# A change to a kernel

A Trainium2 kernel in raw Bass. Each change is traced through the code before it is run; then its result is given, and at the end why.

## The inputs

From the reference program:

~~~python
kernel_name = 'mk_prb_d1_jaxref_r8_bfec6f'
_drawn_inputs = setup_inputs
def setup_inputs(seed: int=0):
    np.random.seed(seed)
    _w = jnp.asarray
    def _L0_attn_setup():
        import jax, jax.numpy as jnp
        import numpy as np
        HEAD_NUM = 16
        NEG_BIG = 1000000.0
        key = jax.random.key(seed)
        ks = jax.random.split(key, 5)
        E = 128
        B, S = (1, 512)
        x = jax.random.normal(ks[0], (B, S, E), dtype=jnp.float32)
        W1 = jax.random.normal(ks[1], (E, 3 * E), dtype=jnp.float32) * (1.0 / np.sqrt(E))
        b1 = jax.random.normal(ks[2], (3 * E,), dtype=jnp.float32) * 0.02
        Wp = jax.random.normal(ks[3], (E, E), dtype=jnp.float32) * (1.0 / np.sqrt(E))
        bp = jax.random.normal(ks[4], (E,), dtype=jnp.float32) * 0.02
        return {'x': x, 'W1': W1, 'b1': b1, 'Wp': Wp, 'bp': bp}
    _L0_attn_in = _L0_attn_setup()
    def _L0_ffn_setup():
        import jax, jax.numpy as jnp
        import numpy as np
        TOP_K = 2
        def _ffn(x, gw, uw, dw):
            return jax.nn.silu(x @ gw.T) * (x @ uw.T) @ dw.T
        key = jax.random.key(seed)
        ks = jax.random.split(key, 8)
        w = lambda k, shape: jax.random.normal(k, shape, jnp.float32) * 0.02
        return dict(x=jax.random.normal(ks[0], (4, 256, 128), jnp.float32), gate_w=w(ks[1], (8, 128)), expert_gate=w(ks[2], (8, 352, 128)), expert_up=w(ks[3], (8, 352, 128)), expert_down=w(ks[4], (8, 128, 352)), shared_gate=w(ks[5], (352, 128)), shared_up=w(ks[6], (352, 128)), shared_down=w(ks[7], (128, 352)))
    _L0_ffn_in = _L0_ffn_setup()
    _d = {'L0_attn_x': _L0_attn_in['x'], 'L0_attn_W1': _L0_attn_in['W1'], 'L0_attn_b1': _L0_attn_in['b1'], 'L0_attn_Wp': _L0_attn_in['Wp'], 'L0_attn_bp': _L0_attn_in['bp'], 'L0_ffn_gate_w': _L0_ffn_in['gate_w'], 'L0_ffn_expert_gate': _L0_ffn_in['expert_gate'], 'L0_ffn_expert_up': _L0_ffn_in['expert_up'], 'L0_ffn_expert_down': _L0_ffn_in['expert_down'], 'L0_ffn_shared_gate': _L0_ffn_in['shared_gate'], 'L0_ffn_shared_up': _L0_ffn_in['shared_up'], 'L0_ffn_shared_down': _L0_ffn_in['shared_down']}
    _x0 = _d['L0_attn_x']
    _d['L0_attn_x'] = jax.random.normal(jax.random.fold_in(jax.random.key(seed), 1), (8, 512, 128), dtype=_x0.dtype)
    del _x0
    return _d
def setup_inputs(seed=0):
    import zlib
    import numpy as np
    out = dict(_drawn_inputs(seed))
    spreads = {}
    factors = {'L0_attn_b1': 17.328,
     'L0_attn_bp': 15.961,
     'L0_ffn_gate_w': 8.0,
     'L0_ffn_expert_gate': 8.0,
     'L0_ffn_expert_up': 8.0,
     'L0_ffn_expert_down': 8.0,
     'L0_ffn_shared_gate': 5.959,
     'L0_ffn_shared_up': 5.908,
     'L0_ffn_shared_down': 5.937}
    for name, (base, spread) in spreads.items():
        noise = np.random.default_rng([zlib.crc32(name.encode()), seed]).standard_normal(out[name].shape)
        drawn = base * np.exp(spread * noise) if base else spread * noise
        out[name] = jnp.asarray(drawn.astype(out[name].dtype))
    for name, factor in factors.items():
        out[name] = (out[name] * factor).astype(out[name].dtype)
    return out
~~~

## The kernel

This version passes the check below. Parts that the changes do not touch are left out, as marked.

~~~python
from contextlib import ExitStack
import concourse.bass as bass
from concourse import mybir
F32 = mybir.dt.float32
F32R = mybir.dt.float32r
BF16 = mybir.dt.bfloat16
I32 = mybir.dt.int32
U32 = mybir.dt.uint32
ALU = mybir.AluOpType
ACT = mybir.ActivationFunctionType
AX = mybir.AxisListType
P = 128
E = 128
B, S = 8, 512
T = B * S
H = 16
D = E // H
NB = S // P
NT = T // P
HG = 4
NG = H // HG
NX = 8
F = 352
FC = 3
FR = F - 2 * P
NTILE = 2 * T // P + NX
SLOTS = NTILE * P
ER = E + 1
NPAIR = NTILE // 2
PR = 2 * P
NOWHERE = 4
SCALE = float(D) ** -0.5
EPS = 1e-5
NEG = -1.0e30
NU = 11
ST_KB = [0, 0, 0, 0, 1, 1, 1, 1, 2, 2, 3]
ST_HEADS = [[0], [1], [2], [3], [0], [1], [2], [3], [0, 1], [2, 3], [0, 1, 2, 3]]
MX_QB = [0, 1, 1, 2, 2, 2, 2, 3, 3, 3, 3]
MX_HEADS = [[0, 1, 2, 3], [0, 1], [2, 3], [0], [1], [2], [3], [0], [1], [2], [3]]
UB = NG * NU
AHEAD = NU + 6
AV_UNITS = [4, 8, 10, 11]
PRIME_AO, PRIME_T, PRIME_F, PRIME_ATOUT, PRIME_A = 1, 2, 1, 1, 1
PRIME_HID, PRIME_HIDT, PRIME_Y = 1, 2, 3
def attention_moe_kernel(nc, x, w_qkv, b_qkv, w_out, b_out, gate_w, e_gu, e_down, s_gu, s_down, out):
    x_tok = x.rearrange("b s e -> (b s) e")
    out_tok = out.rearrange("b s e -> (b s) e")
    q_rows = nc.dram_tensor("q_rows", [H, 3 * D, S], F32, kind="Internal").ap()
    k_rows = nc.dram_tensor("k_rows", [H, 3 * D, S], F32, kind="Internal").ap()
    sorted_x = nc.dram_tensor("sorted_x", [SLOTS, ER], F32, kind="Internal").ap()
    y_tok = nc.dram_tensor("y_tok", [NOWHERE + 2 * T, E], F32, kind="Internal").ap()
    att_T = nc.dram_tensor("att_T", [B, E, S], F32, kind="Internal").ap()
    with ExitStack() as ctx:
        def sb(name, shape, dt=F32, stack=ctx):
            return stack.enter_context(nc.sbuf_tensor(name, shape, dt))
        def ps(name, shape, stack=ctx):
            return stack.enter_context(nc.psum_tensor(name, shape, F32))
        def sem(name):
            return ctx.enter_context(nc.semaphore(name))
# ... lines 60 to 62 left out
        before = sb("before", [P, P], BF16)
# ... lines 64 to 78 left out
        columns = sb("columns", [1, NPAIR + 2, 4], I32)
        lg = sb("lg", [P, NT, NX])
        bn = sb("bn", [P, NT, 6])
        mv = sb("mv", [P, NT, 2])
# ... lines 83 to 91 left out
        def batch_buffers(i):
            q_bd[i] = sb(f"q_bd{i}", [P, H, S], F32R, attn)
            k_st[i] = sb(f"k_st{i}", [P, NG, S], F32R, attn)
            v32[i] = sb(f"v32_{i}", [P, NB, H, 32], F32, attn)
# ... lines 96 to 127 left out
        inv_sum = sb("inv_sum", [P, NB * HG], F32, attn)
        first = ExitStack()
        x_all = sb("x_all", [P, NT, E], F32, first)
        first.close()
        probs = sb("probs", [P, NU, S], F32, attn)
        attn.close()
# ... lines 134 to 168 left out
        ffn.close()
        bank = [ps(f"bank{i}", [P, S]) for i in range(8)]
        st_bank, mx_bank, av_bank = [bank[0], bank[1], bank[4]], bank[2:4], bank[5]
        first_mx_bank = [bank[2], bank[3], bank[4]]
        row_bank, proj_bank = bank[6], bank[7]
        x_ld = [sem(f"x_ld{i}") for i in range(4)]
        ones_ld = [sem(f"ones_ld{i}") for i in range(2)]
# ... lines 176 to 182 left out
        vec_p, stat1, o_half = sem("vec_p"), sem("stat1"), sem("o_half")
        xn_done, xT_done, xnT_done = sem("xn_done"), sem("xT_done"), sem("xnT_done")
        lg_done, lg_kept = sem("lg_done"), sem("lg_kept")
        vec = sem("vec")
        z_ready, e_ready, hot_ready, count_done, counts_kept, base_ready, routed = (
# ... lines 188 to 211 left out
        def half(b, par, n):
            if isinstance(b, int):
                return (b + n) // 2
            return b[1] + (par + n) // 2
        def at(b, par):
            return b if isinstance(b, int) else 2 * b[1] + par
        def shift(t, par, d):
            if isinstance(t, int):
                return t + d, (t + d) % 2
            return ("r", t[1] + (par + d) // 2), (par + d) % 2
        def qkv_bank(b, c):
            return row_bank if isinstance(b, int) and b == 0 and c == 1 else proj_bank
        def sums_of(b, par):
            return o_last if isinstance(b, int) and b == B - 1 else o_sb[par]
        def res_bank_of(b):
            return bank[0] if isinstance(b, int) and b == B - 1 else bank[6]
        def held(engine, value):
            return value if isinstance(value, int) else engine.snap(value)
        def loads_of(t):
            return t.rearrange("(g j) r t -> j r g t", j=HG)
# ... lines 232 to 241 left out
            def constant_rows(par):
                for g in range(NG):
                    sp.dma_start(k_st[par][P - 1:P, g, :].bitcast(F32), one_row[:]).then_inc(ones_ld[par], 16)
# ... lines 245 to 262 left out
            def max_row_in(b, par, g):
                n = at(b, par)
                sp.wait_ge(m_ready, sp.snap(NG * n + g + 1))
                sp.dma_start(q_bd[par][P - 1:P, HG * g:HG * (g + 1), :].bitcast(F32), m_row[g][:].bitcast(F32)).then_inc(m_ld[g], 16)
# ... lines 267 to 296 left out
            def attention(b, par, more, more2):
                n = at(b, par)
                nxt, _ = shift(b, par, 1)
                nxt2, _ = shift(b, par, 2)
                max_row_in(b, par, NG - 1)
                if more:
                    max_row_in(nxt, 1 - par, 0)
                if more2:
                    sp.wait_ge(qk_ld[1 - par], sp.snap(16 * 2 * HG * (half(b, par, 1) + 1)))
                    split_rows_out(nxt2, par)
                if more:
                    max_row_in(nxt, 1 - par, 1)
                if more2:
                    sp.wait_ge(st_done[NU - 1], sp.snap(NG * (n + 1)))
                    split_rows_in(nxt2, par)
                elif more:
                    expert_weights()
                if more:
                    max_row_in(nxt, 1 - par, 2)
                dst = sp.snap(n * E) if not isinstance(n, int) else n * E
                sp.wait_ge(aT_ready, sp.snap(n + 1 + PRIME_ATOUT))
                sp.dma_start(att_T.rearrange("b e s -> (b e) s")[bass.ds(dst, E), :], a_T[:]).then_inc(aT_st, 16)
# ... lines 319 to 324 left out
            def pair_rows(t, n):
                start = sp.snap(n * PR) if not isinstance(n, int) else n * PR
                return t[bass.ds(start, PR), :].rearrange("(k p) e -> p k e", p=P)
# ... lines 328 to 331 left out
            def expert_pair(t, par):
                n = at(t, par)
                sp.wait_ge(xg_tr, sp.snap(n + 1))
                sp.wait_ge(y_rows_kept, sp.snap(n + 1))
                sp.dma_start(xg[par][:], pair_rows(sorted_x, n + 2)).then_inc(xg_ld[par], 16)
# ... lines 337 to 339 left out
            def attention_in(b, par):
                n = at(b, par)
                src = n * E if isinstance(n, int) else sp.snap(n * E)
                sp.dma_start(a_in[par][:], att_T.rearrange("b e s -> (b e) s")[bass.ds(src, E), :]).then_inc(a_ld[par], 16)
            def residual_in(b, par):
                n = at(b, par)
                tok = n * S if isinstance(n, int) else sp.snap(n * S)
                sp.dma_start(x_in[par][:], x_tok[bass.ds(tok, S), :].rearrange("(n p) e -> p n e", p=P)).then_inc(r_ld[par], 16)
# ... lines 348 to 353 left out
            def last_out(b, par):
                n = at(b, par)
                tok = n * S if isinstance(n, int) else sp.snap(n * S)
                sp.wait_ge(o_sum, sp.snap(n + 1))
                sp.dma_start(out_tok[bass.ds(tok, S), :].rearrange("(n p) e -> p n e", p=P), sums_of(b, par)[:]).then_inc(o_st[par], 16)
# ... lines 359 to 378 left out
        def _(pool):
# ... lines 380 to 409 left out
            def link(ins):
                chain[0] += 1
                ins.then_inc(vec_r, 1)
                pool.wait_ge(vec_r, chain[0])
            def over_experts(out, t, op):
                link(pool.tensor_tensor(four[:], t[:, :, 0:4], t[:, :, 4:8], op))
                link(pool.tensor_tensor(two[:], four[:, :, 0:2], four[:, :, 2:4], op))
                link(pool.tensor_tensor(out, two[:, :, 0], two[:, :, 1], op))
            def mask_block(n, g, kb):
                first = ([0] + AV_UNITS)[kb]
                for u in range(first, AV_UNITS[kb]):
                    pool.wait_ge(exp_done[u], n * NG + g + 1)
                heads = len(ST_HEADS[first])
                w = S - kb * P
                diag = probs[:, first:AV_UNITS[kb], 0:heads * w].rearrange("p u (h w) -> p u h w", h=heads)[:, :, :, 0:P]
                pool.affine_select(out=diag, in_=diag, compare_op=ALU.is_ge, fill=0.0, base=0,
                                   pattern=[[0, HG // heads], [0, heads], [1, P]], channel_multiplier=-1).then_inc(masked[kb], 1)
            for kb in range(NB):
                mask_block(0, 0, kb)
            def sum_rows():
                pool.wait_ge(base_ready, 1)
                link(pool.tensor_tensor(slot[:], counts[:, 0], base_row[:, None, :].broadcast_to(each), ALU.add))
                link(pool.tensor_tensor(slot[:], slot[:], upto[:], ALU.add))
                link(pool.tensor_tensor(slot[:], slot[:], counts[:, 1], ALU.subtract))
            def choose_rows(c):
                link(pool.tensor_tensor(hot[c][:], hot[c][:], slot[:], ALU.mult))
                over_experts(slot_f[:, c, :], hot[c], ALU.add)
            def keep_slots():
                pool.tensor_copy(slot_idx[:], slot_f[:]).then_inc(routed, 1)
                pool.wait_ge(routed, 1)
                pool.wait_ge(fill_done, 32)
            def number_rows(c):
                pool.iota(xn_rows[:, :, E:ER], pattern=[[P, NT], [0, 1]], base=NOWHERE + c * T, channel_multiplier=1,
                          allow_small_or_imprecise_dtypes=True).then_inc(rows_numbered, 1)
                pool.wait_ge(rows_numbered, c + 1)
# ... lines 445 to 471 left out
                (wout_hi[:], wout_lo[:], wout[:]), (sdn_hi[:, 0:2], sdn_lo[:, 0:2], sdn[:, 0:2]),
                (sdn_hi[0:FR, 2], sdn_lo[0:FR, 2], sdn[0:FR, 2])]
            every = NPAIR // (len(splits) + 1)
            for t in range(NPAIR):
                pool.wait_ge(y_rows_kept, t + 1)
                pool.wait_ge(y_out, t + 1 + PRIME_Y)
                for k in range(2):
                    pool.indirect_dma_start(y_tok, bass.IndirectOffsetOnAxis(ap=y_rows[:, t, k:k + 1], axis=0),
                                            y_sb[t % 2][:, k, :], None).then_inc(y_st[t % 2], 16)
                if t == 0:
                    pool.wait_ge(f_done, B + PRIME_F)
                    pool.wait_ge(aT_st, 16 * (B + 1))
                    pool.wait_ge(w_late, 16 * 5)
                if t % every == 0 and t // every < len(splits):
                    hi, lo, whole = splits[t // every]
                    pool.tensor_copy(hi, whole).then_inc(shared_high, 1)
                    pool.wait_ge(shared_high, t // every + 1)
                    pool.tensor_tensor(lo, whole, hi.bitcast(F32), ALU.subtract).then_inc(shared_split, 1)
            def low_parts(b, par):
                n = at(b, par)
                for c in range(FC):
                    m = min(P, F - c * P)
                    pool.wait_ge(shid_high, FC * n + c + 1)
                    pool.tensor_tensor(s_hid_lo[par][0:m, c, :], s_hid[0:m, c, :], s_hid_hi[par][0:m, c, :].bitcast(F32),
                                       ALU.subtract).then_inc(shid_split, 1)
                pool.wait_ge(a_high, n + 1)
                pool.tensor_tensor(a_lo[par][:], a_in[par][:], a_hi[par][:].bitcast(F32), ALU.subtract).then_inc(a_split, 1)
            with pool.Fori(0, B // 2) as i:
                for par in range(2):
                    low_parts(("r", i), par)
        @block.tensor
        def _(pe):
            def project(n, c, done):
                pe.matmul(qkv_bank(n, c)[:], wqkv[:, c, :], xnT[:, bass.ds(n * S, S)], start=True, stop=True).then_inc(done, 1)
            def v_transposes(n):
                pe.wait_ge(v_biased, n + 1)
                for k in range(NB):
                    ins = pe.transpose(proj_bank[:, k * P:(k + 1) * P], vT[:, k * P:(k + 1) * P], ident[:])
                ins.then_inc(v_tr, 1)
            def max_unit(par, g, u, dst):
                qb, heads = MX_QB[u], MX_HEADS[u]
                w = (qb + 1) * P
                for i, j in enumerate(heads):
                    pe.matmul(dst[:, i * w:(i + 1) * w], q_bd[par][0:P - 1, HG * g + j, qb * P:(qb + 1) * P],
                              k_st[par][0:P - 1, g, 0:w], start=(i == 0), stop=False, skip_group_check=True)
                nh = len(heads)
                diag = dst[:, 0:nh * w].rearrange("p (h w) -> p h w", h=nh)[:, :, qb * P:w]
                pe.matmul(diag, ident_bf[:], mask_qk[:, 0:nh, :], start=False, stop=True, skip_group_check=True).then_inc(mx_done[u], 1)
            def max_transposes(g, groups):
                pe.wait_ge(red_done[NU - 1], groups)
                pe.transpose(row_bank[0:HG * NB, 0:P], neg_max[:, g].rearrange("p h n -> p (h n)"), ident[:]).then_inc(m_tr, 1)
            def score_unit(par, g, u, dst):
                kb, heads = ST_KB[u], ST_HEADS[u]
                w = S - kb * P
                nh = len(heads)
                h0 = HG * g + heads[0]
                pe.matmul(dst[:, 0:nh * w], k_st[par][:, g, kb * P:(kb + 1) * P], q_bd[par][:, h0:h0 + nh, kb * P:S],
                          start=True, stop=True).then_inc(st_done[u], 1)
            def value_bundle(par, g, kb, groups):
                pe.wait_ge(masked[kb], groups)
                for j in range(HG):
                    u, lo = [(j, 0), (4 + j, 0), (8 + j // 2, j % 2 * 2 * P), (10, j * P)][kb]
                    w = S - kb * P
                    ins = pe.matmul(av_bank[32 * j:32 * j + 32, kb * P:S], v32[par][:, kb, HG * g + j, :], probs[:, u, lo:lo + w],
                                    start=(kb == 0), stop=(kb == NB - 1), skip_group_check=True)
                ins.then_inc(av_done[kb], 1)
            def to_tokens(g):
                for k in range(NB):
                    ins = pe.transpose(row_bank[:, k * P:(k + 1) * P], av_sb[g % 2][:, k * P:(k + 1) * P], ident[:])
                ins.then_inc(t_done, 1)
            def to_features():
                for k in range(NB):
                    ins = pe.transpose(row_bank[:, k * P:(k + 1) * P], a_tok[:, k, :], ident[:])
                ins.then_inc(f_done, 1)
            def x_transposes(b):
                pe.wait_ge(xn_done, b + 1)
                if b >= 2:
                    pe.wait_ge(xnT_done, b - 1)
                for n in range(NB):
                    ins = pe.transpose(bank[b % 2][:, n * P:(n + 1) * P], xn_rows[:, b * NB + n, 0:E], ident[:])
                ins.then_inc(xT_done, 1)
            def router_block(n):
                ins = pe.matmul(lg_bank[:, n * NX:(n + 1) * NX], xnT[:, n * P:(n + 1) * P], gate[:],
                                start=(n == 0), stop=True, skip_group_check=True)
                if n == NT - 1:
                    ins.then_inc(lg_done, 1)
            def router(b):
                pe.wait_ge(xnT_done, b + 1)
                for n in range(b * NB, (b + 1) * NB):
                    router_block(n)
            def first_project(n, c):
                if n:
                    pe.wait_ge(qk_split, 2 * n + c)
                pe.wait_ge(xnT_done, n + 1)
                project(n, c, v_proj if c == 2 else qk_proj)
            lg_bank = bank[5]
            pe.wait_ge(consts, 1)
            pe.wait_ge(w_early, 48)
            x_transposes(0)
            first_project(0, 0)
            first_project(0, 1)
            x_transposes(1)
            x_transposes(2)
            x_transposes(3)
            for b in range(3):
                router(b)
            x_transposes(4)
            router(3)
            x_transposes(5)
            router(4)
            router(5)
            x_transposes(6)
            x_transposes(7)
            def count_tokens():
                pe.wait_ge(hot_ready, 1)
                pe.wait_ge(qk_split, 2 * 3)
                n = NT * NX
                chosen = hot_bf[:].rearrange("p n x -> p (n x)")
                pe.matmul(proj_bank[:, 0:n], before[:], chosen, start=True, stop=True, skip_group_check=True)
                pe.matmul(proj_bank[:, n:2 * n], ones_bf[:], chosen, start=False, stop=True, skip_group_check=True).then_inc(count_done, 1)
            pe.wait_ge(consts, 3)
            pe.wait_ge(qk_ld[0], 16 * 2 * HG)
            pe.wait_ge(ones_ld[0], 16 * NG)
            pe.wait_ge(xnT_done, B)
            def first_max_unit(v):
                g, u = divmod(v, NU)
                if v >= 3:
                    pe.wait_ge(red_done[(v - 3) % NU], (v - 3) // NU + 1)
                max_unit(0, g, u, first_mx_bank[v % 3])
                first = 6 * NB
                for n in range(first + v * (NT - first) // AHEAD, first + (v + 1) * (NT - first) // AHEAD):
                    if v < AHEAD:
                        router_block(n)
            for v in range(NU):
                first_max_unit(v)
            max_transposes(0, 1)
            for v in range(NU, AHEAD):
                first_max_unit(v)
            first_project(1, 0)
            pe.wait_ge(m_ld[0], 16)
            for u in range(NU):
                if u >= 2:
                    pe.wait_ge(exp_done[u - 2], 1)
                score_unit(0, 0, u, st_bank[(u + 1) % 2])
                for v in range(AHEAD + 3 * u, min(AHEAD + 3 * u + 3, UB)):
                    first_max_unit(v)
                if u == 3:
                    pe.wait_ge(m_ready, 1)
                    max_transposes(1, 2)
                if u == 0:
                    first_project(1, 1)
                if u == 3:
                    pe.wait_ge(qk_split, 4)
                    project(0, 2, v_proj)
                if u == 5:
                    v_transposes(0)
                if u == 7:
                    pe.wait_ge(m_ready, 2)
                    max_transposes(2, 3)
                if u == 8:
                    pe.wait_ge(v_ready, 1)
                    pe.wait_ge(lg_kept, 1)
                    value_bundle(0, 0, 0, 1)
            pe.wait_ge(m_ready, 3)
            pe.wait_ge(red_done[8], NG)
            pe.wait_ge(ones_ld[1], 16 * NG)
            g_bank, u_bank = bank[0:2], bank[2:4]
            xgT_bank, hidT_bank, y_bank = bank[4], bank[5:7], bank[7]
            def load_columns(step):
                clamped = "DVE clamps the expert before it multiplies"
                _, cols = nc.values_load_multi_w_load_instructions(
                    columns[0:1, bass.ds(step, 1), :].rearrange("o s c -> o (s c)"), engines=[mybir.EngineType.PE], min_val=0,
                    max_val=(NX - 1) * 2 * F, skip_runtime_bounds_check_because=clamped)
                return [c if k < 2 else nc.s_assert_within(c, 0, (NX - 1) * FC * E, skip_runtime_bounds_check_because=clamped)
                        for k, c in enumerate(cols)]
            def x_step(t, par):
                n = at(t, par)
                pe.wait_ge(xg_ld[par], 16 * (half(t, par, 0) + 1))
                for k in range(2):
                    ins = pe.transpose(xgT_bank[:, k * P:(k + 1) * P], xg[par][:, k, 0:E], ident[:])
                ins.then_inc(xg_tr, 1)
            def gate_up(par, cols, step):
                pe.wait_ge(xg_split, step)
                hi, lo = (w[:].rearrange("p x a f -> p (x a f)") for w in (egu_hi, egu_lo))
                for k in range(2):
                    g, u = g_bank[k][:, 0:F], u_bank[k][:, 0:F]
                    gate_cols, up_cols = bass.ds(cols[k], F), bass.ds(cols[k] + F, F)
                    pe.matmul(g, xgT_hi[par][:, k, :], hi[:, gate_cols], start=True, stop=False)
                    pe.matmul(g, xgT_hi[par][:, k, :], lo[:, gate_cols], start=False, stop=False)
                    pe.matmul(u, xgT_hi[par][:, k, :], hi[:, up_cols], start=True, stop=False)
                    pe.matmul(u, xgT_hi[par][:, k, :], lo[:, up_cols], start=False, stop=False)
                    pe.matmul(g, xgT_lo[par][:, k, :], hi[:, gate_cols], start=False, stop=True)
                    pe.matmul(u, xgT_lo[par][:, k, :], hi[:, up_cols], start=False, stop=True).then_inc(gu_done, 1)
            def down(par, cols, step):
                pe.wait_ge(hidT_done, step)
                pe.wait_ge(y_out, step)
                w = edn[:].rearrange("p x c e -> p (x c e)")
                for k in range(2):
                    for c in range(FC):
                        m = min(P, F - c * P)
                        ins = pe.matmul(y_bank[:, k * E:(k + 1) * E], hidT[par][0:m, c, k, :], w[0:m, bass.ds(cols[2 + k] + c * E, E)],
                                        start=(c == 0), stop=(c == FC - 1))
                ins.then_inc(y_done, 1)
            def hid_transposes(step):
                pe.wait_ge(hid_done, step)
                for k in range(2):
                    for c in range(FC):
                        m = min(P, F - c * P)
                        col = (c % 2 * 2 + k) * P
                        ins = pe.transpose(hidT_bank[c // 2][0:m, col:col + P], hid[:, k, c * P:c * P + m], ident[:])
                ins.then_inc(hid_tr, 1)
            def after_gate_up(t, par, has_next, has_t, has_1):
                n = at(t, par)
                step = held(pe, n + 2)
                if has_next or has_1:
                    cols = load_columns(n + 1)
                if has_next:
                    x_step(*shift(t, par, 1))
                if has_1:
                    down(1 - par, cols, step)
                if has_t:
                    hid_transposes(step)
                if has_next:
                    gate_up(1 - par, cols, step)
            def attention(b, par, more, more2):
                n = at(b, par)
                for k in range(NG):
                    g = (k + 1) % NG
                    spar = par if g else 1 - par
                    finished, scored = held(pe, n * NG + k + 1), held(pe, n * NG + k + 2)
                    before_max, with_max = held(pe, (n + 1) * NG + k), held(pe, (n + 1) * NG + k + 1)
                    for u in range(NU):
                        s = k * NU + u
                        if g or more:
                            if u == 0:
                                pe.wait_ge(m_ld[g], 16 * (n + 1 if g else n + 2))
                                if g == 0:
                                    pe.wait_ge(v_ready, n + 2)
                            if not more:
                                if s == 0:
                                    pe.wait_ge(red_done[NU - 1], B * NG)
                                if s < 4:
                                    pe.wait_ge(exp_done[NU - 1], finished)
                                else:
                                    pe.wait_ge(exp_done[(s - 4) % NU], n * NG + (s - 4) // NU + 2)
                                score_unit(spar, g, u, bank[s % 4])
                            else:
                                if u >= 3:
                                    pe.wait_ge(exp_done[u - 3], scored)
                                else:
                                    pe.wait_ge(exp_done[(9, 10, 8)[u]], finished)
                                score_unit(spar, g, u, st_bank[u % 3])
                        if more:
                            if s == 0:
                                pe.wait_ge(qk_ld[1 - par], 16 * 2 * HG * (half(b, par, 1) + 1))
                            if u >= 2:
                                pe.wait_ge(red_done[u - 2], with_max)
# ... lines 729 to 762 left out
                            if isinstance(n, int) and n == 1:
                                pe.wait_ge(counts_kept, 1)
                            project(n + 1, 2, v_proj)
                        if more and s == 8:
                            v_transposes(n + 1)
                        if more2 and s == 13:
                            pe.wait_ge(v_ready, n + 2)
                            project(n + 2, 0, qk_proj)
                        if more2 and s == 19:
                            pe.wait_ge(qk_split, 2 * (n + 2) + 1)
                            project(n + 2, 1, qk_proj)
            for b in range(2):
                attention(b, b, True, True)
            with pe.Fori(1, B // 2 - 1) as i:
                for par in range(2):
                    attention(("r", i), par, True, True)
            attention(B - 2, 0, True, False)
            attention(B - 1, 1, False, False)
            pe.wait_ge(aT_ready, B + PRIME_ATOUT)
            pe.wait_ge(edn_ld, 16 * FC)
            pe.wait_ge(w_late, 16 * 5)
            after_gate_up(0, 0, True, True, False)
            after_gate_up(1, 1, True, True, True)
            with pe.Fori(1, NPAIR // 2 - 1) as i:
                for par in range(2):
                    after_gate_up(("r", i), par, True, True, True)
            tok_bank = bank[7]
            def shared_up(t, par, chunks=range(FC)):
                n = at(t, par)
                for c in chunks:
                    m = min(P, F - c * P)
                    if not (isinstance(n, int) and n == 0):
                        pe.wait_ge(shid_done, FC * (n - 1) + c + 1)
                    tok = bass.ds(n * S, S)
                    for a in range(2):
                        dst, cols = bank[2 * c + a][0:m, :], slice(c * P, c * P + m)
                        pe.matmul(dst, sgu_hi[:, a, cols], xn_hi[:, tok], start=True, stop=False)
                        pe.matmul(dst, sgu_hi[:, a, cols], xn_lo[:, tok], start=False, stop=False)
                        ins = pe.matmul(dst, sgu_lo[:, a, cols], xn_hi[:, tok], start=False, stop=True)
                    ins.then_inc(sgu_done, 1)
            def shared_down(t, par):
                n = at(t, par)
                res_bank = res_bank_of(t)
                if not (isinstance(n, int) and n in (0, B - 1)):
                    pe.wait_ge(res_out, n)
                rows = [slice(0, min(P, F - c * P)) for c in range(FC)]
                for c, r in enumerate(rows):
                    pe.wait_ge(shid_high, FC * n + c + 1)
                    pe.matmul(res_bank[:], sdn_hi[r, c, :], s_hid_hi[par][r, c, :], start=(c == 0), stop=False)
                    pe.matmul(res_bank[:], sdn_lo[r, c, :], s_hid_hi[par][r, c, :], start=False, stop=False)
                pe.wait_ge(a_high, n + 1)
                pe.matmul(res_bank[:], wout_hi[:], a_hi[par][:], start=False, stop=False)
                pe.matmul(res_bank[:], wout_lo[:], a_hi[par][:], start=False, stop=False)
                for c, r in enumerate(rows):
                    pe.wait_ge(shid_split, FC * n + c + 1)
                    pe.matmul(res_bank[:], sdn_hi[r, c, :], s_hid_lo[par][r, c, :], start=False, stop=False)
                pe.wait_ge(a_split, n + 1)
                pe.matmul(res_bank[:], wout_hi[:], a_lo[par][:], start=False, stop=True).then_inc(res_done, 1)
            def back_to_tokens(t, par):
                n = at(t, par)
                pe.wait_ge(res_out, n + 1)
                if not (isinstance(n, int) and n == 0):
                    pe.wait_ge(o_sum, n)
                for k in range(NB):
                    ins = pe.transpose(tok_bank[:, k * P:(k + 1) * P], resT[:, k * P:(k + 1) * P], ident[:])
                ins.then_inc(o_tr, 1)
            for t in range(NPAIR - 2, NPAIR):
                after_gate_up(t, t % 2, t + 1 < NPAIR, True, True)
            pe.wait_ge(shared_split, B + 5)
            shared_up(0, 0, range(2))
            after_gate_up(NPAIR, NPAIR % 2, False, False, True)
            shared_up(0, 0, range(2, FC))
            shared_up(1, 1)
            shared_down(0, 0)
            with pe.Fori(1, B // 2) as i:
                for par in range(2):
                    shared_up(("r", i), par)
                    back_to_tokens(*shift(("r", i), par, -2))
                    shared_down(*shift(("r", i), par, -1))
            shared_down(B - 1, 1)
            back_to_tokens(B - 2, 0)
            back_to_tokens(B - 1, 1)
        @block.scalar
        def _(act):
            def split_high(n, c):
                dst, wr = ((q_hi, q_wr), (k_hi, k_wr))[c]
                act.wait_ge(qk_proj, 2 * n + c + 1)
                if not (isinstance(n, int) and n == 0):
                    act.wait_ge(wr, 48 * n)
                act.activation(dst[:], qkv_bank(n, c)[:], ACT.Identity, bias=bqkv[:, c:c + 1]).then_inc(qk_hi, 1)
            def first_std(i):
                act.wait_ge(stats, i + 1)
                q = slice(i * NT // 4, (i + 1) * NT // 4)
                act.activation(std[:, q], var[:, q], ACT.Sqrt).then_inc(std_done, 1)
            def xT_out(b):
                act.wait_ge(xT_done, b + 1)
                act.activation(xnT[:, b * S:(b + 1) * S], bank[b % 2][:], ACT.Copy).then_inc(xnT_done, 1)
            act.wait_ge(w_early, 48)
            first_std(0)
            xT_out(0)
            first_std(1)
            split_high(0, 0)
            split_high(0, 1)
            xT_out(1)
            first_std(2)
            for b in range(2, 5):
                xT_out(b)
            first_std(3)
            for b in range(5, 8):
                xT_out(b)
            act.wait_ge(lg_done, 1)
            act.activation(lg[:].rearrange("p n x -> p (n x)"), bank[5][:, 0:NT * NX], ACT.Copy).then_inc(lg_kept, 1)
            split_high(1, 0)
            split_high(1, 1)
            def exp_unit(g, u, groups, groups_before, src):
                w = (S - ST_KB[u] * P) * len(ST_HEADS[u])
                act.wait_ge(st_done[u], groups)
                if u in (0, 4, 8, 10) and groups_before is not None:
                    act.wait_ge(av_done[(0, 4, 8, 10).index(u)], groups_before)
                act.activation(probs[:, u, 0:w], src[:, 0:w], ACT.Exp, scale=SCALE).then_inc(exp_done[u], 1)
            g_bank, xgT_bank, y_bank = bank[0:2], bank[4], bank[7]
            def x_out(t, par):
                n = at(t, par)
                act.wait_ge(xg_tr, n + 1)
                if not (isinstance(n, int) and n < 2):
                    act.wait_ge(gu_done, 2 * n - 2)
                act.activation(xgT_hi[par][:].rearrange("p k m -> p (k m)"), xgT_bank[:, 0:PR], ACT.Copy).then_inc(xgT_done, 1)
            def attention(b, par, more, more2):
                n = at(b, par)
                for k in range(NG):
                    g = (k + 1) % NG
                    finished, scored = held(act, n * NG + k + 1), held(act, n * NG + k + 2)
                    for u in range(NU):
                        if g or more:
                            exp_unit(g, u, scored, finished, st_bank[u % 3] if more else bank[(k * NU + u) % 4])
                        if not more and k == NG - 1 and u == 0:
                            x_out(0, 0)
                        if u == (4 if more else 3):
                            for kb in range(NB):
                                act.wait_ge(av_done[kb], finished)
                            act.wait_ge(t_done, finished)
                            act.activation(av_sb[k % 2][:], av_bank[:], ACT.Copy).then_inc(av_out, 1)
                        s = k * NU + u
                        if isinstance(n, int) and n == 0 and s == 7:
                            act.wait_ge(z_ready, 1)
                            act.activation(prob[:], logit[:], ACT.Exp).then_inc(e_ready, 1)
                        if isinstance(n, int) and n == 0 and s == 40:
                            act.wait_ge(count_done, 1)
                            act.activation(counts[:].rearrange("p a n x -> p (a n x)"), proj_bank[:], ACT.Copy).then_inc(counts_kept, 1)
                        if more2 and s == 14:
                            split_high(n + 2, 0)
                        if more2 and s == 20:
                            split_high(n + 2, 1)
            for u in range(NU):
                exp_unit(0, u, 1, None, st_bank[(u + 1) % 2])
            for b in range(2):
                attention(b, b, True, True)
            with act.Fori(1, B // 2 - 1) as i:
                for par in range(2):
                    attention(("r", i), par, True, True)
            attention(B - 2, 0, True, False)
            attention(B - 1, 1, False, False)
            def sigmoid_part(t, par):
                n = at(t, par)
                for k in range(2):
                    act.wait_ge(gu_done, 2 * n + k + 1)
                    act.wait_ge(hid_done, n + PRIME_HID)
                    act.activation(sg[:, k, :], g_bank[k][:, 0:F], ACT.Silu).then_inc(sg_done, 1)
            def result(t, par):
                n = at(t, par)
                act.wait_ge(y_done, n + 1)
                if not (isinstance(n, int) and n < 2):
                    act.wait_ge(y_st[par], 16 * 2 * half(t, par, 0))
                act.activation(y_sb[par][:].rearrange("p k e -> p (k e)"), y_bank[:, 0:2 * E], ACT.Copy).then_inc(y_out, 1)
            def expert_step(t, par, has_t, has_next, has_1):
                if has_t:
                    sigmoid_part(t, par)
                if has_next:
                    x_out(*shift(t, par, 1))
                if has_1:
                    result(*shift(t, par, -1))
            expert_step(0, 0, True, True, False)
            expert_step(1, 1, True, True, True)
            with act.Fori(1, NPAIR // 2 - 1) as i:
                for par in range(2):
                    expert_step(("r", i), par, True, True, True)
            for t in range(NPAIR - 2, NPAIR + 1):
                expert_step(t, t % 2, t < NPAIR, t + 1 < NPAIR, True)
            def shared_sigmoid(n, c):
                m = min(P, F - c * P)
                act.wait_ge(sgu_done, FC * n + c + 1)
                if not (isinstance(n, int) and n == 0):
                    act.wait_ge(shid_done, FC * (n - 1) + c + 1)
                act.activation(s_sig[0:m, c, :], bank[2 * c][0:m, :], ACT.Silu).then_inc(ssig_done, 1)
            def hidden_high(n, par, c):
                m = min(P, F - c * P)
                act.wait_ge(shid_done, FC * n + c + 1)
                if c == 0 and not (isinstance(n, int) and n < 2):
                    act.wait_ge(res_done, n - 1)
                act.activation(s_hid_hi[par][0:m, c, :], s_hid[0:m, c, :], ACT.Copy).then_inc(shid_high, 1)
            def shared_step(t, par):
                n = at(t, par)
                shared_sigmoid(n, 0)
                for c in range(1, FC):
                    shared_sigmoid(n, c)
                    hidden_high(n, par, c - 1)
                hidden_high(n, par, FC - 1)
                act.wait_ge(a_ld[par], 16 * (half(t, par, 0) + 1))
                act.activation(a_hi[par][:], a_in[par][:], ACT.Copy).then_inc(a_high, 1)
            def result_out(t, par):
                n = at(t, par)
                act.wait_ge(res_done, n + 1)
                if not (isinstance(n, int) and n == 0):
                    act.wait_ge(o_tr, n)
                act.activation(resT[:], res_bank_of(t)[:], ACT.Identity, bias=bout[:, 0:1]).then_inc(res_out, 1)
            shared_step(0, 0)
            with act.Fori(0, B // 2 - 1) as i:
                for par in range(2):
                    shared_step(*shift(("r", i), par, 1))
                    result_out(("r", i), par)
            shared_step(B - 1, 1)
            result_out(B - 2, 0)
            result_out(B - 1, 1)
        @block.vector
        def _(dve):
            chain = [0]
            def link(ins):
                chain[0] += 1
                ins.then_inc(vec, 1)
                dve.wait_ge(vec, chain[0])
            dve.memset(one_row[:], 1.0).then_inc(ones_set, 1)
            link(dve.memset(columns[:], 0))
            for i, (s_, n_) in enumerate(((av_out, PRIME_AO), (t_done, PRIME_T), (f_done, PRIME_F), (aT_ready, PRIME_ATOUT), (aT_st, 16), (a_done, PRIME_A),
                                            (hid_done, PRIME_HID), (hidT_done, PRIME_HIDT), (y_out, PRIME_Y))):
                dve.memset(primed[:, i:i + 1], 0.0).then_inc(s_, n_)
            QT = NT // 4
            def block_stats(i):
                dve.wait_ge(x_ld[i], 16)
                for n in range(i * QT, (i + 1) * QT):
                    ins = dve.bn_stats(bn[:, n, :], x_all[:, n, :])
                ins.then_inc(stat1, 1)
            def variance(i):
                q = slice(i * QT, (i + 1) * QT)
                dve.wait_ge(stat1, i + 1)
                for n in range(i * QT, (i + 1) * QT):
                    ins = dve.bn_aggr(mv[:, n, :], bn[:, n, :])
                link(ins)
                dve.tensor_scalar(var[:, q], mv[:, q, 1], EPS, None, ALU.add).then_inc(stats, 1)
            def normal_scale(i):
                q = slice(i * QT, (i + 1) * QT)
                dve.wait_ge(std_done, i + 1)
                link(dve.reciprocal(rstd[:, q], std[:, q]))
                link(dve.scalar_tensor_tensor(out=newton[:, q], in0=rstd[:, q], scalar=-0.5, in1=rstd[:, q], op0=ALU.mult, op1=ALU.mult))
                link(dve.tensor_tensor(newton[:, q], newton[:, q], var[:, q], ALU.mult))
                link(dve.scalar_tensor_tensor(out=rstd[:, q], in0=newton[:, q], scalar=1.5, in1=rstd[:, q], op0=ALU.add, op1=ALU.mult))
            def normal_rows(b):
                for n in range(b * NB, (b + 1) * NB):
                    ins = dve.tensor_scalar(xn_rows[:, n, 0:E], x_all[:, n, :], mv[:, n, 0:1], rstd[:, n:n + 1], ALU.subtract, ALU.mult)
                ins.then_inc(xn_done, 1)
            def split_low(n, c):
                hi, lo, wr = ((q_hi, q_lo, q_wr), (k_hi, k_lo, k_wr))[c]
                dve.wait_ge(qk_hi, 2 * n + c + 1)
                if not (isinstance(n, int) and n == 0):
                    dve.wait_ge(wr, 48 * n)
                dve.scalar_tensor_tensor(out=lo[:], in0=qkv_bank(n, c)[:], scalar=bqkv[:, c:c + 1], in1=hi[:].bitcast(F32),
                                         op0=ALU.add, op1=ALU.subtract).then_inc(qk_split, 1)
            def value_bias(n):
                dve.wait_ge(v_proj, n + 1)
                if not (isinstance(n, int) and n == 0):
                    dve.wait_ge(v_tr, n)
                dve.tensor_scalar(vT[:], proj_bank[:], bqkv[:, 2:3], None, ALU.add).then_inc(v_biased, 1)
# ... lines 1034 to 1063 left out
            def route_exponents():
                dve.wait_ge(lg_kept, 1)
                link(dve.tensor_reduce(pick[:], lg[:], AX.X, ALU.max))
                dve.tensor_tensor(logit[:], lg[:], pick[:, :, None].broadcast_to(each), ALU.subtract).then_inc(z_ready, 1)
            def route_probabilities():
                dve.wait_ge(e_ready, 1)
                link(dve.tensor_reduce(pick[:], prob[:], AX.X, ALU.add))
                link(dve.reciprocal(pick[:], pick[:]))
                link(dve.tensor_tensor(prob[:], prob[:], pick[:, :, None].broadcast_to(each), ALU.mult))
            def route_best(c):
                if c == 1:
                    link(dve.scalar_tensor_tensor(out=prob[:], in0=hot[0][:], scalar=-4.0, in1=prob[:], op0=ALU.mult, op1=ALU.add))
                link(dve.tensor_reduce(best[c][:], prob[:], AX.X, ALU.max))
                link(dve.tensor_tensor(cand[:], prob[:], best[c][:, :, None].broadcast_to(each), ALU.is_equal))
# ... lines 1078 to 1083 left out
            def route_chosen():
                dve.tensor_tensor(hot_bf[:], hot[0][:], hot[1][:], ALU.add).then_inc(hot_ready, 1)
            def route_weights():
                link(dve.scalar_tensor_tensor(out=pick[:], in0=best[0][:], scalar=1e-20, in1=best[1][:], op0=ALU.add, op1=ALU.add))
                link(dve.reciprocal(pick[:], pick[:]))
                for c in range(2):
                    link(dve.tensor_tensor(topw[:, c, :], best[c][:], pick[:], ALU.mult))
            def route_blocks():
                dve.wait_ge(counts_kept, 1)
                for x in range(NX):
                    ins = dve.tensor_tensor_scan(upto[:, :, x], ones_f[:], counts[:, 1, :, x], 0.0, ALU.mult, ALU.add)
                link(ins)
# ... lines 1096 to 1115 left out
            def max_rows(n, g):
                dve.wait_ge(m_tr, n * NG + g + 1)
                if not (isinstance(n, int) and n == 0):
                    dve.wait_ge(m_ld[g], 16 * n)
                dve.tensor_copy(m_row[g][:], row_bank[0:HG * NB, 0:P]).then_inc(m_ready, 1)
# ... lines 1121 to 1131 left out
            for u in range(UB):
                reduce_unit(u // NU, u % NU, first_mx_bank[u % 3], u // NU + 1)
                if u == NU - 1:
                    max_rows(0, 0)
                if u == AHEAD - 1:
                    split_low(1, 0)
                if u == AHEAD + 2:
                    split_low(1, 1)
                if u == AHEAD + 12:
                    max_rows(0, 1)
                    value_bias(0)
                if u == AHEAD + 18:
                    value_rows(0, 0)
            max_rows(0, 2)
            def x_low(t, par):
                n = at(t, par)
                dve.wait_ge(xgT_done, n + 1)
                dve.tensor_tensor(xgT_lo[par][:].rearrange("p k m -> p (k m)"), bank[4][:, 0:PR],
                                  xgT_hi[par][:].bitcast(F32).rearrange("p k m -> p (k m)"), ALU.subtract).then_inc(xg_split, 1)
            def result_rows(t, par):
                n = at(t, par)
                dve.wait_ge(xg_ld[par], 16 * (half(t, par, 0) + 1))
                dve.tensor_tensor(y_rows[:, bass.ds(n, 1), :].rearrange("p o k -> p (o k)"), xg[par][:, :, E], nowhere[:, par], ALU.max).then_inc(y_rows_kept, 1)
# ... lines 1155 to 1160 left out
            def attention(b, par, more, more2):
                n = at(b, par)
                for k in range(NG):
                    with_max = held(dve, (n + 1) * NG + k + 1)
                    for u in range(NU):
                        s = k * NU + u
                        if more:
                            reduce_unit(k, u, mx_bank[s % 2], with_max)
                        if u == 4 and k == 0:
                            max_rows(n, NG - 1)
                        if u == 4 and k and more:
                            max_rows(n + 1, k - 1)
                        if u == 0 and not more and k == NG - 1:
                            x_low(0, 0)
                            result_rows(0, 0)
                        if u == 7:
                            normalise(n, k)
                        if u == 7 and not more and k < NG - 1:
                            for x in range(3 * k, min(3 * k + 3, NX)):
                                split_weights(x)
                        if isinstance(n, int) and n == 0:
                            if s == 2:
                                route_exponents()
                            if s == 10:
                                route_probabilities()
                            if s in (12, 20):
                                route_best(s // 20)
                            if s in (17, 23):
                                route_choice(s // 20)
                            if s == 27:
                                route_chosen()
                            if s == 31:
                                route_weights()
                        if isinstance(n, int) and n == 1:
                            if s == 2:
                                route_blocks()
                            if s == 10:
                                route_rows()
                            if s == 17:
                                route_tiles()
                        if more and s == 5:
                            value_bias(n + 1)
                        if more and s == 9:
                            value_rows(n + 1, 1 - par)
                        if more2 and s == 15:
                            split_low(n + 2, 0)
                        if more2 and s == 21:
                            split_low(n + 2, 1)
                        if u == 10 and k == NG - 1:
                            dve.wait_ge(f_done, n + 1 + PRIME_F)
                            dve.wait_ge(aT_st, 16 * (n + 1))
                            dve.tensor_copy(a_T[:], row_bank[:]).then_inc(aT_ready, 1)
# ... lines 1213 to 1218 left out
            attention(B - 1, 1, False, False)
            u_bank, hidT_bank = bank[2:4], bank[5:7]
            def hidden(t, par):
                n = at(t, par)
# ... lines 1223 to 1235 left out
            def expert_step(t, par, has_next):
                hidden(t, par)
                if has_next:
                    x_low(*shift(t, par, 1))
                hiddenT_out(t, par)
                if has_next:
                    result_rows(*shift(t, par, 1))
# ... lines 1243 to 1249 left out
            def shared_hidden(t, par):
                n = at(t, par)
                for c in range(FC):
                    m = min(P, F - c * P)
                    dve.wait_ge(ssig_done, FC * n + c + 1)
                    if not (isinstance(n, int) and n == 0):
                        dve.wait_ge(shid_split, FC * (n - 1) + c + 1)
                    dve.tensor_tensor(s_hid[0:m, c, :], s_sig[0:m, c, :], bank[2 * c + 1][0:m, :], ALU.mult).then_inc(shid_done, 1)
            def add_choices(t, par):
                n = at(t, par)
# ... lines 1260 to 1271 left out
            def add_rest(t, par):
                n = at(t, par)
                dve.wait_ge(o_half, 2 * n + 2)
                dve.wait_ge(o_tr, n + 1)
                dve.tensor_tensor(sums_of(t, par)[:], sums_of(t, par)[:], bank[7][:].rearrange("p (n e) -> p n e", e=E), ALU.add).then_inc(o_sum, 1)
            shared_hidden(0, 0)
            shared_hidden(1, 1)
# ... lines 1279 to 1287 left out
_OUTS = [((B, S, E), "float32")]
def kernel(L0_attn_x, L0_attn_W1, L0_attn_b1, L0_attn_Wp, L0_attn_bp, L0_ffn_gate_w, L0_ffn_expert_gate,
# ... lines 1290 to 1305 left out
    for name, a in laid_out.items():
        a = np.ascontiguousarray(a)
        arrays[f"in_{name}"] = a
        args[name] = nc.dram_tensor(f"in_{name}", a.shape, mybir.dt.from_np(a.dtype), kind="ExternalInput").ap()
    (shape, dtype), = _OUTS
    out = nc.dram_tensor("out_0", shape, mybir.dt.from_np(np.dtype(dtype)), kind="ExternalOutput").ap()
# ... lines 1312 to 1315 left out
~~~

## The check

Each version is built for the chip and then run in the instruction-level simulator with its race detector on. The run must end, and the outputs must be finite and agree with the reference within bounds. A version can fail by a data race, a semaphore race, a deadlock, NaN or inf, wrong values, a read of memory that it has not written, or a refusal by the build. The simulator fills memory that was never written with NaN and refuses most reads of bytes that still belong to an earlier tile.

## Change 1, to the kernel above

~~~diff
--- before.py
+++ after.py
@@ -579,7 +579,6 @@
             router(3)
             x_transposes(5)
             router(4)
-            router(5)
             x_transposes(6)
             x_transposes(7)
             def count_tokens():
@@ -592,22 +591,18 @@
             pe.wait_ge(consts, 3)
             pe.wait_ge(qk_ld[0], 16 * 2 * HG)
             pe.wait_ge(ones_ld[0], 16 * NG)
-            pe.wait_ge(xnT_done, B)
             def first_max_unit(v):
                 g, u = divmod(v, NU)
                 if v >= 3:
                     pe.wait_ge(red_done[(v - 3) % NU], (v - 3) // NU + 1)
                 max_unit(0, g, u, first_mx_bank[v % 3])
-                first = 6 * NB
-                for n in range(first + v * (NT - first) // AHEAD, first + (v + 1) * (NT - first) // AHEAD):
-                    if v < AHEAD:
-                        router_block(n)
             for v in range(NU):
                 first_max_unit(v)
             max_transposes(0, 1)
             for v in range(NU, AHEAD):
                 first_max_unit(v)
             first_project(1, 0)
+            pe.wait_ge(xnT_done, B)
             pe.wait_ge(m_ld[0], 16)
             for u in range(NU):
                 if u >= 2:
@@ -615,6 +610,9 @@
                 score_unit(0, 0, u, st_bank[(u + 1) % 2])
                 for v in range(AHEAD + 3 * u, min(AHEAD + 3 * u + 3, UB)):
                     first_max_unit(v)
+                if 1 <= u < 7:
+                    for n in range(5 * NB + 2 * (u - 1), 5 * NB + 2 * u):
+                        router_block(n)
                 if u == 3:
                     pe.wait_ge(m_ready, 1)
                     max_transposes(1, 2)
@@ -870,8 +868,6 @@
             first_std(3)
             for b in range(5, 8):
                 xT_out(b)
-            act.wait_ge(lg_done, 1)
-            act.activation(lg[:].rearrange("p n x -> p (n x)"), bank[5][:, 0:NT * NX], ACT.Copy).then_inc(lg_kept, 1)
             split_high(1, 0)
             split_high(1, 1)
             def exp_unit(g, u, groups, groups_before, src):
@@ -915,6 +911,9 @@
                             split_high(n + 2, 1)
             for u in range(NU):
                 exp_unit(0, u, 1, None, st_bank[(u + 1) % 2])
+                if u == 6:
+                    act.wait_ge(lg_done, 1)
+                    act.activation(lg[:].rearrange("p n x -> p (n x)"), bank[5][:, 0:NT * NX], ACT.Copy).then_inc(lg_kept, 1)
             for b in range(2):
                 attention(b, b, True, True)
             with act.Fori(1, B // 2 - 1) as i:
~~~

### Trace

1. Hunks, in order.
 - PE: `router(5)` is removed between `router(4)` and `x_transposes(6)` (bank 5, `xnT`, `gate`).
 - PE: `pe.wait_ge(xnT_done, B)` moves from before the first max units to after `first_project(1, 0)`. The `router_block` calls leave `first_max_unit`.
 - PE: in the score loop, for `1 <= u < 7`, two `router_block(n)` calls per trip are added.
 - ACT: the wait on `lg_done` and the copy bank 5 → `lg` (incrementing `lg_kept`) leave the place before `split_high(1, 0)`.
 - ACT: the same two lines reappear after `exp_unit(0, 6, ...)`.

2. Are all 32 blocks still written once? `router(0)` to `router(4)` give n = 0..19. The new range starts at 20 + 2(u-1): u=1 gives 20, 21; u=3 gives 24, 25; u=6 gives 30, 31. That totals 32. `if n == NT - 1` therefore increments `lg_done` once, at u=6, after every other block in PE order.

3. Is `xnT` ready for blocks 20..31? They need batches 5 to 7. `router(5)` waited for 6 in `router`; the new blocks have no wait of their own, but the moved wait `pe.wait_ge(xnT_done, B)` (8) stands before the score loop. It closes the question.

4. What did that wait also protect for the max units, which now run before it?
 - They write `first_mx_bank`, banks 2, 3, 4. The transposes use `bank[b % 2]`, banks 0 and 1, so no write meets the pending ACT copies.
 - Their operands `q_bd[0]` and `k_st[0]` are still covered by `qk_ld[0]` and `ones_ld[0]`; `consts` >= 3 remains too.
 - `max_transposes(0, 1)` writes bank 6, which `first_project(0, 1)` filled earlier. It waits on `red_done[NU - 1]`. DVE issues those reductions after `split_low(0, 1)` if that call sits in its unprinted opening; independently, `qk_ld[0]` follows the loading of the split rows. Lines of `split_rows_out` are left out. The printed `split_low` waits `qk_hi` 2, so ACT's read of bank 6 precedes as well.
 - `first_project(1, 0)` waits `qk_split` 2 and `xnT_done` 2 itself.

5. Score units write banks 1, 0, 1, ... starting with `st_bank[1]`. The last ACT reads there are `xT_out(6)` and `xT_out(7)`; the moved wait for 8 precedes `score_unit(0, 0, 0, ...)`. Closed.

6. `probs` takes the space of `x_all`, since `first.close()` comes before it. Could exp now run before DVE finished reading `x_all`? ACT issues `xT_out(7)` first, which waits `xT_done` 8, which PE reaches only after `xn_done` 8. All `normal_rows` are done by then.

7. Bank 5 accumulation: block 0 has `start=(n == 0)`, clearing the bits of the bank. The Trainium skill's PSUM page says a matmul without the flag overwrites where the bit is clear; each block has its own eight columns. No other printed write reaches bank 5 until `value_bundle(0, 0, 0, 1)` at u=8. So the widened time span leaves the values alone.

8. Can bank 5 be touched by PE and ACT together? ACT reads after `lg_done`, meaning after block 31 completes. PE's next write to it follows `pe.wait_ge(lg_kept, 1)` at u=8. Ordered both ways.

9. Deadlock, early part: ACT now reaches `split_high(1, 0)` without `lg_done`; it needs `qk_proj` 3 from `first_project(1, 0)`, which depends on max units and DVE only. `split_high(1, 1)` needs `qk_proj` 4, issued at PE u=0 after `qk_split` 3, from DVE's `split_low(1, 0)` at its u=16. No circle.

10. Deadlock, score loop. At u=2 PE waits `exp_done[0]`; ACT supplies it. At u=6 PE waits `exp_done[4]`, issues units 35, 36, 37 needing reductions 32, 33, 34, then blocks 30, 31. DVE at 29 needs `m_tr` 2, given at PE u=3, and `v_proj` 1, also u=3. Unit 29 is issued at u=4, which needs only `exp_done[2]`. `v_transposes(0)` at u=5 needs `v_biased` 1 from DVE at 29. None of these needs ACT past exp 6. ACT then waits `lg_done`, gets it, copies. PE u=7 needs `exp_done[5]`; u=8 needs `exp_done[6]` (already incremented before the copy) and `lg_kept`. `value_rows` and `reduce_unit` are partly unprinted; the forecast does not assume their content.

11. The reader of `lg`: `route_exponents` waits `lg_kept` 1 at s=2 of batch 0, and ACT's `z_ready` wait comes at s=7 of the same batch, after the prologue. Order holds.

12. The riskiest new access is ACT's late read of bank 5 just ahead of the value products; `pe.wait_ge(lg_kept, 1)` closes it. The moved `xnT_done` wait covers the new router reads and score banks. No printed line gives a fault, so a pass is forecast.

Verdict before the run: it passes the check (chance of passing: 93 in 100).

### Result

The version passed the check.

## Why change 1 passed

A near version failed with a data race:

~~~text
PsumBankConflict: PSUM bank conflict (core 0): PE WRITE(bank1) and the earlier Activation READ(bank1) both use PSUM bank 1, partitions 0-31, and nothing orders them: the earlier instruction is Activation instruction #14 and engine PE is only synchronized with Activation instructions through #12.
Prior Instruction I-7833 : ACT Activation wait:S[xT_done]>=8 out=[dt.float32@xnT_set+3584:[[4096, 128], [1, 512]]] in=[dt.float32@bank1_set:[[512, 128], [1, 512]], 0, 1, 0] func=ActivationFunctionType.Copy  update:S[xnT_done]++1
[cut]
~~~

From that version to this one:

~~~diff
--- before.py
+++ after.py
@@ -603,4 +603,5 @@
                 first_max_unit(v)
             first_project(1, 0)
+            pe.wait_ge(xnT_done, B)
             pe.wait_ge(m_ld[0], 16)
             for u in range(NU):
@@ -611,5 +612,4 @@
                     first_max_unit(v)
                 if 1 <= u < 7:
-                    pe.wait_ge(xnT_done, B)
                     for n in range(5 * NB + 2 * (u - 1), 5 * NB + 2 * u):
                         router_block(n)
~~~

The weak spot is the delayed `pe.wait_ge(xnT_done, B)`. The first score unit writes `st_bank[(0 + 1) % 2]`, which is bank 1, and the second writes bank 0. ACT's last copies out of those banks are `xT_out(7)` and `xT_out(6)`. Only the wait for 8 orders `xT_out(7)` before PE's bank 1 write at u=0, and in this version it stands before the score loop.

The near version put that wait inside `if 1 <= u < 7:`, which comes after `score_unit` in a trip and is skipped at u=0. Its message names ACT instruction #14, waiting `xT_done` >= 8 and reading bank 1: that is `xT_out(7)`. Counting ACT's printed prologue, #12 is `xT_out(5)`. `x_transposes(7)` waits for `xnT_done` 6, so PE was synchronized only that far. The unordered PE write is likely `score_unit(0, 0, 0, ...)`, since the PE side is cut. At u=1 the bank 0 write also precedes the near version's wait, but it is ordered already: `first_project(1, 1)` at u=0 waits for `qk_split` 3, which follows `split_high(1, 0)`, issued by ACT after both copies.

The deciding rule is in the message and the Trainium skill's PSUM page: two engines on one bank and quadrant must be ordered. The postponed `lg` copy is closed by `lg_done` and by `pe.wait_ge(lg_kept, 1)`.

On a chip. No chip run of this version is shown, and a pass in the simulator leaves that open.

The trace in hindsight. The forecast was right, and step 5 decided it: the moved wait for 8 precedes the first writes to banks 1 and 0, and the near version's run shows that bank 1 needs it. Step 10 has one false phrase: "Unit 29 is issued at u=4, which needs only `exp_done[2]`". `first_max_unit(29)` also waits for `red_done[4]` to reach 3, the reduction of unit 26. DVE reaches that before its trip 29, so the deadlock conclusion stands. Step 9's "which depends on max units and DVE only" is also too narrow: `first_project(1, 0)` waits for `xnT_done` 2, as step 4 says, but ACT makes that copy before `split_high(1, 0)`, so there is still no circle. Step 12 ranks the late bank 5 read as riskiest, while the near run failed on bank 1; the step still credits the wait with the score banks. Steps 4 and 10 touch left-out lines in `split_rows_out`, `value_rows` and `reduce_unit`; the passing run settles those doubts for the simulator only.

To carry over. When a wait is moved later or into a conditional part of a loop, list every PSUM bank that the engine writes before the new place, the first trip included, and check which other engine's last read of each bank that wait alone had ordered.
